# A change to a kernel

A Trainium2 kernel in raw Bass. Each change is traced through the code before it is run; then its result is given, and at the end why.

## The inputs

From the reference program:

~~~python
kernel_name = 'mk_lm_tower_d1_tok_ids1024_r4_ac8eb6'
~~~

The reference program's inputs, by name, type and shape:

~~~text
x: int32 [2, 2048]
L0_tok_emb: float32 [8000, 256]
L0_tok_wq: float32 [256, 256]
L0_tok_bq: float32 [256]
L0_tok_wk: float32 [256, 256]
L0_tok_bk: float32 [256]
L0_tok_wv: float32 [256, 256]
L0_tok_bv: float32 [256]
L0_tok_wo: float32 [256, 256]
L0_tok_bo: float32 [256]
L0_attn_f_in_w: float32 [1024, 256]
L0_attn_f_conv_w: float32 [512, 4]
L0_attn_f_conv_b: float32 [512]
L0_attn_f_xproj_w: float32 [48, 512]
L0_attn_f_dt_w: float32 [512, 16]
L0_attn_f_dt_b: float32 [512]
L0_attn_f_A_log: float32 [512, 16]
L0_attn_f_D: float32 [512]
L0_attn_f_out_w: float32 [256, 512]
L0_attn_b_in_w: float32 [1024, 256]
L0_attn_b_conv_w: float32 [512, 4]
L0_attn_b_conv_b: float32 [512]
L0_attn_b_xproj_w: float32 [48, 512]
L0_attn_b_dt_w: float32 [512, 16]
L0_attn_b_dt_b: float32 [512]
L0_attn_b_A_log: float32 [512, 16]
L0_attn_b_D: float32 [512]
L0_attn_b_out_w: float32 [256, 512]
L0_ffn_U1: float32 [256, 64]
L0_ffn_V1: float32 [64, 1024]
L0_ffn_b1: float32 [1024]
L0_ffn_U2: float32 [1024, 64]
L0_ffn_V2: float32 [64, 256]
L0_ffn_b2: float32 [256]
~~~

## The kernel

This version passes the check below. Parts that the changes do not touch are left out, as marked.

~~~python
import concourse.bass as bass
from concourse import mybir
from contextlib import ExitStack, contextmanager
import numpy as np
FP32 = mybir.dt.float32
BF16 = mybir.dt.bfloat16
I32 = mybir.dt.int32
U32 = mybir.dt.uint32
ALU = mybir.AluOpType
ACT = mybir.ActivationFunctionType
AX = mybir.AxisListType
P = 128
B, S, D = 2, 2048, 256
T = B * S
VOCAB = 8000
H, DK = 16, 16
HG = 4
G = B * H // HG
PARTS = 3
Q_PART = [0, 0, 1, 1, 0, 2, 1]
K_PART = [0, 1, 0, 1, 2, 0, 2]
KQ = DK * len(Q_PART)
KQM = KQ + PARTS
CH = 512
NC = S // CH
NT = S // P
KD = D // P
VW = 32
LN_EPS = 1e-5
DI, DS, DC, R = 512, 16, 4, 16
ND = DI // P
X_DT, X_B, X_C = 0, 32, 64
XPW = X_C + DS
FF, RK = 1024, 64
TWO_BF16_ONES = float(np.array([0x3F803F80], np.uint32).view(np.float32)[0])
ONE = 1
@contextmanager
def semaphores(nc):
    taken = []
    def sem(name, start=ONE):
        taken.append(nc.alloc_semaphore(name=name))
        if start:
            nc.sync.sem_inc(taken[-1], start)
        return taken[-1]
    yield sem
    nc.clear_and_free_semaphores(taken)
    nc.all_engine_barrier()
def identity(pool, tile, cleared, done):
    pool.memset(tile, 0.0).then_inc(cleared, 1)
    pool.wait_ge(cleared, ONE + 1)
    pool.affine_select(out=tile, in_=tile, compare_op=ALU.not_equal, fill=1.0, base=0,
                       pattern=[[-1, tile.shape[1]]], channel_multiplier=1).then_inc(done, 1)
def embed_and_project(nc, sem, x, emb, weights, biases, q_scr, k_scr, v_all):
    with ExitStack() as ctx:
        def sb(name, shape, dt):
            return ctx.enter_context(nc.sbuf_tensor(name, shape, dt))
        def pb(name, shape, dt):
            return ctx.enter_context(nc.psum_tensor(name, shape, dt))
        ident = sb("p_ident", [P, P], FP32)
# ... lines 60 to 62 left out
        NI = T // P
# ... lines 64 to 89 left out
        def chunks(eng):
            with eng.Fori(0, B) as b:
                with eng.Fori(0, NC // 2) as j:
                    for buf in range(2):
                        yield b, j * 2 + buf, b * NC + j * 2 + buf, buf
# ... lines 95 to 114 left out
            def _(pool):
                identity(nc.gpsimd, ident[:, :], cleared, ident_ok)
                for b, c, n, buf in chunks(pool):
                    pool.wait_ge(rows_free, ONE + n + 1)
                    pool.wait_ge(ids_ok, ONE + 1)
                    nc.gpsimd.tensor_copy(ids_c[:, buf], ids_t[:, bass.ds(n * 4, 4)]).then_inc(ids_copied, 1)
                    pool.wait_ge(ids_copied, ONE + n + 1)
                    pool.nop(nofuse=True)
                    for t in range(4):
                        nc.gpsimd.indirect_dma_start(
                            rows[:, buf, t], None, emb,
                            bass.IndirectOffsetOnAxis(ids_c[:, buf, t:t + 1], 0)).then_inc(rows_in[buf], 16)
# ... lines 127 to 160 left out
            def _(act):
                act.wait_ge(w_in, ONE + 96)
                for b, c, n, buf in chunks(act):
                    act.wait_ge(ht_ps, ONE + n + 1)
                    nc.scalar.activation(hT[:, buf], ps_t[:, :, :], ACT.Copy).then_inc(ht_ok, 1)
                    for a in range(2):
                        act.wait_ge(mm_done[a], ONE + n + 1)
                        act.wait_ge(parts_ok[a], ONE + n)
                        for m in range(KD):
                            nc.scalar.activation(full[a][:, m], ps_qk[a][:, m], ACT.Identity,
                                                 bias=b_col[a][:, m:m + 1]).then_inc(full_ok[a], 1)
# ... lines 172 to 207 left out
    win = sb("w_in", [P, 2, 2 * DI // P, D], FP32)
# ... lines 209 to 231 left out
    def load(eng):
        for z, w in enumerate(dirs):
            eng.dma_start(win[:, z], w["in_w"].rearrange("(m p) k -> p m k", p=P)).then_inc(loaded, 16)
            eng.dma_start(xp[:, z], w["xproj_w"]).then_inc(loaded, 16)
            eng.dma_start(dtw[:, z], w["dt_w"].rearrange("(k p) r -> p k r", p=P)).then_inc(loaded, 16)
            eng.dma_start(ow[:, z], w["out_w"].rearrange("(m p) k -> p m k", p=P)).then_inc(loaded, 16)
    def clear():
        nc.gpsimd.memset(xp_t[:, :, :, :], 0.0).then_inc(pads_ok, 1)
    def transpose(pe, i):
        src, rows, cols, _ = blocks[i]
        if i == 0:
            pe.wait_ge(loaded, ONE + 8 * 16)
        if i >= len(banks):
            pe.wait_ge(copied, ONE + i - len(banks) + 1)
        nc.tensor.transpose(banks[i % len(banks)][0:cols, 0:rows], src, ident[0:rows, 0:rows]).then_inc(transposed, 1)
    def copy(act, i):
        _, rows, cols, dsts = blocks[i]
        if i == 0:
            act.wait_ge(pads_ok, ONE + 1)
        act.wait_ge(transposed, ONE + i + 1)
        for dst, a, b in dsts:
            last = nc.scalar.activation(dst, banks[i % len(banks)][0:cols, a:b], ACT.Copy)
        last.then_inc(copied, 1)
    def store(eng):
        eng.wait_ge(copied, ONE + len(blocks))
        for z in range(2):
            eng.dma_start(win_scr[z].rearrange("(k p) m -> p k m", p=P), win_t[:, z]).then_inc(stored, 16)
            eng.dma_start(xp_scr[z], xp_t[:, z]).then_inc(stored, 16)
            eng.dma_start(dtw_scr[z], dtw_t[:, z]).then_inc(stored, 16)
            eng.dma_start(ow_scr[z], ow_t[:, z]).then_inc(stored, 16)
    return load, clear, transpose, copy, store, len(blocks), copied, stored
def attention(nc, sem, q_scr, k_scr, v_all, o_scr, weights):
    with ExitStack() as ctx:
        def sb(name, shape, dt):
            return ctx.enter_context(nc.sbuf_tensor(name, shape, dt))
        def pb(name, shape, dt):
            return ctx.enter_context(nc.psum_tensor(name, shape, dt))
# ... lines 269 to 273 left out
        ident = sb("a_ident", [P, P], BF16)
        NM = HG * NC
# ... lines 276 to 302 left out
        BLK = NM * NC
        AHEAD = 2
        NEG = 15
        ITEMS = BLK + 1
        def item(i):
            return i if i < NEG else i + 1
        def bank(i):
            return ps_m[:, item(i) % 3]
        ps_n = ps_m[0:PARTS * NM, NEG % 3].bitcast(BF16)[:, 0:P]
        def groups(eng, body):
            with eng.Fori(0, (G - 2) // 2) as i:
                for buf in range(2):
                    body(i * 2 + buf, buf, False)
            body(G - 2, 0, False)
            body(G - 1, 1, True)
        def groups_first(eng, body):
            body(0, 0, True, False)
            with eng.Fori(0, (G - 2) // 2) as i:
                body(i * 2 + 1, 1, False, False)
                body(i * 2 + 2, 0, False, False)
            body(G - 1, 1, False, True)
        with nc.Block() as block:
# ... lines 325 to 339 left out
                def store_neg(m, buf, c):
                    sp.wait_ge(neg_t, ONE + m + 1)
                    for i in range(PARTS):
                        dst = q_st[KQ + i:KQ + i + 1, buf, bass.ds(c, 1)].rearrange("a c h (s n) -> a (c h s) n", n=P)
                        sp.dma_start(dst, neg_rows[i * NM:(i + 1) * NM, :]).then_inc(neg_in, 16)
                    sp.wait_ge(neg_in, ONE + 16 * PARTS * (m + 1))
                    sp.nop(nofuse=True)
# ... lines 347 to 354 left out
                def store_out(g, c):
                    sp.wait_ge(o_copied, ONE + g * NC + c + 1)
                    for h in range(HG):
                        sp.dma_start(o_scr[bass.ds(g, 1), h, :, bass.ds(c * CH, CH)].rearrange("g r s -> (g r) s"),
                                     o_sb[h * VW:h * VW + DK + 1, :]).then_inc(o_stored, 16)
                def body(g, buf, last):
                    with sp.Fori(1, NC) as c:
                        store_neg(g * NC + c, buf, c)
                        store_out(g, c - 1)
                    if not last:
                        store_neg(g * NC + NC, 1 - buf, 0)
                    store_out(g, NC - 1)
                    if not last:
                        if not (isinstance(g, int) and g == G - 2):
                            sp.wait_ge(scored, ONE + (g + 1) * NC * NT * 2)
                            load(g + 2, buf)
# ... lines 371 to 382 left out
                def stage_v(g, buf):
                    pool.nop(nofuse=True)
                    nc.gpsimd.tensor_copy(
                        v_st[:, buf, :, :, 0:DK],
                        v_all.rearrange("p b g t (h d) -> p (b g) t h d", d=DK)[:, bass.ds(g, 1)]
                        .rearrange("p g t h d -> p (g t) h d")).then_inc(v_staged, 1)
# ... lines 389 to 404 left out
                def body(g, buf, last):
                    if not last:
                        pool.wait_ge(pv_done, ONE + g * NC * NT)
                        pool.nop(nofuse=True)
                        stage_v(g + 1, 1 - buf)
                    with pool.Fori(AHEAD, NC if last else NC + AHEAD) as c:
                        split(g * NC + c)
                groups(pool, body)
            @block.tensor
            def _(pe):
# ... lines 415 to 431 left out
                def transpose_neg(m, read):
                    pe.wait_ge(neg_split, ONE + m + 1)
                    pe.wait_ge(m_maxed, ONE + read)
                    pe.nop(nofuse=True)
                    nc.tensor.transpose(ps_n, neg_parts[:, :, :].rearrange("p a m -> p (a m)"),
                                        ident[:, :]).then_inc(neg_ps, 1)
                def values(buf, t):
                    for h in range(HG):
                        last = nc.tensor.matmul(ps_o[h * VW:(h + 1) * VW, :], v_st[:, buf, t, h],
                                                probs[:, t % 2, h], start=t == 0, stop=t == NT - 1)
                    last.then_inc(pv_done, 1)
# ... lines 443 to 446 left out
                    def maximum():
                        nonlocal taken
                        if m_buf is not None:
                            loads = 16 * len(Q_PART) * (g + (3 if buf else 2)) if m_buf != buf else None
                            max_blocks(e + AHEAD, m_buf, m_c, taken, taken + 1, loads)
                            taken += 1
# ... lines 453 to 477 left out
                PER_BLOCK = 2
                W_BLOCKS = w_count // PER_BLOCK
# ... lines 480 to 506 left out
            def _(act):
                def copy_neg(m):
                    act.wait_ge(neg_ps, ONE + m + 1)
                    act.wait_ge(neg_in, ONE + 16 * PARTS * m)
                    nc.scalar.activation(neg_rows[:, :], ps_n, ACT.Copy).then_inc(neg_t, 1)
                def copy_out(e):
                    act.wait_ge(pv_done, ONE + NT * e)
                    act.wait_ge(o_stored, ONE + 16 * HG * (e - 1))
                    nc.scalar.activation(o_sb[:, :], ps_o[:, :], ACT.Copy).then_inc(o_copied, 1)
                def chunk(g, c, first, with_neg):
                    e = g * NC + c
                    for t in range(NT):
                        if t >= 1 or not first:
                            act.wait_ge(pv_done, ONE + e * NT + t - 1)
                        for half in range(2):
                            if with_neg and t == 3 and half == 1:
                                copy_neg(e + 1)
                            act.wait_ge(scored, ONE + e * NT * 2 + t * 2 + half + 1)
                            nc.scalar.activation(probs[:, t % 2, 2 * half:2 * half + 2], ps_s[half][:, :, :], ACT.Exp,
                                                 scale=float(DK) ** -0.5).then_inc(exped, 1)
                        if t == 0 and not first:
                            copy_out(e)
# ... lines 529 to 534 left out
                def body(g, buf, first, last):
                    chunk(g, 0, first, True)
                    with act.Fori(1, NC - 1 if last else NC) as c:
                        chunk(g, c, False, True)
                    if last:
                        chunk(g, NC - 1, False, False)
# ... lines 541 to 544 left out
            def _(dve):
                def maxima(m):
                    for i in range(BLK):
                        dve.wait_ge(m_scored, ONE + m * BLK + i + 1)
                        if i == 0:
                            dve.wait_ge(neg_ok, ONE + m)
                        nc.vector.reduce_max(mx[:, i // NC, i % NC:i % NC + 1], bank(i), AX.X).then_inc(m_maxed, 1)
                    dve.wait_ge(m_maxed, ONE + m * BLK + BLK + 2)
                    dve.wait_ge(neg_split, ONE + m)
                    nc.vector.reduce_max(neg[:, :], mx[:, :, :], AX.X, negate=True).then_inc(neg_ok, 1)
                for buf in range(2):
                    nc.vector.memset(k_st[96:128, buf].rearrange("p h s -> p (h s)").bitcast(FP32),
                                     TWO_BF16_ONES).then_inc(ones_ok, 1)
                dve.sem_inc(m_maxed, 2)
                with dve.Fori(0, G * NC) as m:
                    maxima(m)
def normalize(nc, dve, h, stats, mv, std, rstd, xn, sems, n):
    step, mv_ok, std_ok, xn_ok = sems
    for t in range(4):
        last = nc.vector.bn_stats(stats[:, t], h[:, t])
# ... lines 565 to 568 left out
        last = nc.vector.bn_aggr(mv[:, t], stats[:, t])
# ... lines 570 to 574 left out
        last = nc.vector.tensor_scalar(xn[:, t], h[:, t], mv[:, t, 0:1], rstd[:, t:t + 1], ALU.subtract, ALU.mult)
    last.then_inc(xn_ok, 1)
def batch_chunks(eng):
    with eng.Fori(0, B) as b:
        with eng.Fori(0, NC // 2) as j:
            for buf in range(2):
                yield b, j * 2 + buf, b * NC + j * 2 + buf, buf
def in_steps(eng, begin, finish):
    chunks = T // CH
    begin(0, 0)
    with eng.Fori(0, chunks // 2 - 1) as i:
        for buf in (1, 0):
            n = 2 * i + 2 - buf
            begin(n, buf)
            finish(n - 1, 1 - buf)
    begin(chunks - 1, 1)
    finish(chunks - 2, 0)
    finish(chunks - 1, 1)
def attention_out(nc, sem, o_scr, inv_scr, wo, bo, h_scr, xn_scr):
    with ExitStack() as ctx:
        def sb(name, shape, dt):
            return ctx.enter_context(nc.sbuf_tensor(name, shape, dt))
        def pb(name, shape, dt):
            return ctx.enter_context(nc.psum_tensor(name, shape, dt))
        ident = sb("o_ident", [P, P], FP32)
# ... lines 600 to 607 left out
        xn = sb("o_xn", [P, 2, 4, D], FP32)
# ... lines 609 to 617 left out
        inv_ok, on_ok, h_ps, h_ok = sem("o_inv_ok"), sem("o_on_ok"), sem("o_h_ps"), sem("o_h_ok")
# ... lines 619 to 622 left out
        with nc.Block() as block:
# ... lines 624 to 642 left out
            def _(pool):
                identity(nc.gpsimd, ident[:, :], cleared, ident_ok)
                nc.gpsimd.memset(eps[:, :], LN_EPS).then_inc(eps_ok, 1)
            @block.tensor
            def _(pe):
                pe.wait_ge(w_in, ONE + 32)
                pe.wait_ge(ident_ok, ONE + 1)
                def transposes(n, buf):
                    pe.wait_ge(xn_ok, ONE + n + 1)
                    pe.wait_ge(t_ok, ONE + n - buf)
                    for t in range(4):
                        for k in range(KD):
                            last = nc.tensor.transpose(ps_t[:, buf, k, t * P:(t + 1) * P], xn[:, buf, t, k * P:(k + 1) * P],
                                                       ident[:, :])
                    last.then_inc(t_ps, 1)
                def project(n, buf):
                    pe.wait_ge(on_ok, ONE + n + 1)
                    pe.wait_ge(h_ok, ONE + n - buf)
                    for t in range(4):
                        for k in range(KD):
                            last = nc.tensor.matmul(ps_h[:, buf, t], o_n[:, buf, k, t * P:(t + 1) * P], w[:, k],
                                                    start=k == 0, stop=k == KD - 1)
                    last.then_inc(h_ps, 1)
                in_steps(pe, project, transposes)
            @block.scalar
            def _(act):
# ... lines 669 to 676 left out
                for b, c, n, buf in batch_chunks(act):
# ... lines 678 to 680 left out
                    act.wait_ge(x_stored[buf], ONE + (n - buf) * 8)
                    nc.scalar.activation(xt[:, buf], ps_t[:, buf], ACT.Copy).then_inc(t_ok, 1)
                    act.dma_start(h_scr[bass.ds(n * 4, 4)].rearrange("t p d -> p t d"), h[:, buf]).then_inc(h_stored[buf], 16)
                    act.wait_ge(t_ok, ONE + n + 1)
# ... lines 685 to 690 left out
            def _(dve):
                def scale(n, buf):
                    dve.wait_ge(in_ok[buf], ONE + (n - buf) * 32 + 64)
                    dve.wait_ge(h_ps, ONE + n - buf)
                    nc.vector.tensor_tensor(o_n[:, buf], o_in[:, buf], inv[:, buf], ALU.mult).then_inc(on_ok, 1)
                def norm(n, buf):
                    dve.wait_ge(h_ps, ONE + n + 1)
                    dve.wait_ge(h_stored[buf], ONE + (n - buf) * 8)
                    nc.vector.tensor_tensor(h[:, buf], ps_h[:, buf], bias[:, None, :].to_broadcast([P, 4, D]),
                                            ALU.add).then_inc(h_ok, 1)
                    dve.wait_ge(h_ok, ONE + n + 1)
                    dve.wait_ge(t_ps, ONE + n - buf)
                    normalize(nc, dve, h[:, buf], stats, mv, std[:, :], rstd[:, :], xn[:, buf], (step, mv_ok, std_ok, xn_ok), n)
                dve.wait_ge(sums_in, ONE + 16 * NC)
                nc.vector.reciprocal(sums[:, :], sums[:, :]).then_inc(inv_ok, 1)
                dve.wait_ge(w_in, ONE + 32)
                in_steps(dve, scale, norm)
NX = 2
NA = 2
TILES = ND * DS
NTB = CH // P
NDA, NHS, NG, NDB = 5, 8, 4, 3
LAG = 4
X_DT, X_B, X_C = 0, 32, 64
XPW = X_C + DS
CQ = 4
CAP = 20.0
def mamba(nc, sem, dirs, win_scr, xp_scr, dtw_scr, xn_scr, y_scr, c_scr):
    with ExitStack() as ctx:
        def sb(name, shape, dt):
            return ctx.enter_context(nc.sbuf_tensor("m_" + name, shape, dt))
        def pb(name, shape, dt):
            return ctx.enter_context(nc.psum_tensor("m_" + name, shape, dt))
        def s_(name):
            return sem("m_" + name, 0)
        STEPS = 2 * B * NC
        LAST = STEPS * TILES
        def where(s):
            z, b, p = s // (B * NC), s // NC % B, s % NC
            return z, b, p, (NC - 1 - p if z else p)
        ident = sb("ident", [P, P], FP32)
        win = sb("win", [P, 2, KD, 2 * DI], FP32)
        wxp = sb("wxp", [P, 2, ND, XPW], FP32)
        wdt = sb("wdt", [R, 2, DI], FP32)
        conv_w = sb("conv_w", [P, 2, ND, DC], FP32)
        cols = sb("cols", [P, 2, 3, ND], FP32)
        a_cur = sb("a_cur", [P, 2, ND, DS], FP32)
        taps = sb("taps", [P, 2, ND, DC, P], FP32)
        skips = sb("skips", [P, 2, ND, P], FP32)
        xn = sb("xn", [P, 2, KD, CH], FP32)
# ... lines 741 to 743 left out
        proj = sb("proj", [XPW, 2, CH], FP32)
        bt = sb("bt", [P, 2, NTB, DS], FP32)
        delta = sb("delta", [P, 2, ND, CH], FP32)
        du = sb("du", [P, ND, CH], FP32)
        dut = sb("dut", [P, 2, NTB, DI], FP32)
        cb = sb("cb", [P, 2, CQ, CH], FP32)
        db = sb("db", [P, NDB, NTB, P], FP32)
        da = sb("da", [P, NDA, CH], FP32)
        hs = sb("hs", [P, NHS, CH], FP32)
        g = sb("g", [P, NG, CH], FP32)
        carry = sb("carry", [P, DS, ND], FP32)
        ps_y = pb("ps_y", [P, ND, CH], FP32)
        ps_x = pb("ps_x", [P, NX, CH], FP32)
        ps_a = pb("ps_a", [P, NA, CH], FP32)
        cleared, ident_ok = sem("m_cleared"), sem("m_ident_ok")
        w_in, win_in, xn_in = s_("w_in"), s_("win_in"), [s_("xn_in0"), s_("xn_in1")]
        taps_ok, a_exp, a_ok = s_("taps_ok"), s_("a_exp"), s_("a_ok")
        filled, taken, conved = s_("filled"), s_("taken"), s_("conved")
        z_ok, x_ok, delta_ok, du_ok = s_("z_ok"), s_("x_ok"), s_("delta_ok"), s_("du_ok")
        capped, e_ok, ln_ok = s_("capped"), s_("e_ok"), s_("ln_ok")
        c_out, c_in = s_("c_out"), [s_("c_in0"), s_("c_in1")]
        db_ok, da_ok, bu_ps, h_ok, carry_ok = s_("db_ok"), s_("da_ok"), s_("bu_ps"), s_("h_ok"), s_("carry_ok")
        g_ok, summed, y_ok = s_("g_ok"), s_("summed"), s_("y_ok")
        stored = [s_("stored0"), s_("stored1")]
        XH, CONV, PROJ, BT, DELTA, Z, DUT = 0, 4, 8, 9, 10, 14, 18
        FILLS = 22
        TAKES = FILLS - 2 * ND
        def takes(s, j):
            return s * TAKES + (j if j < CONV else j - ND if j < DELTA else j - 2 * ND) + 1
        def evacuated(eng, f):
            s, j = divmod(f, FILLS)
            if CONV <= j < PROJ:
                eng.wait_ge(conved, s * ND + j - CONV + 1)
            elif DELTA <= j < Z:
                eng.wait_ge(delta_ok, s * ND + j - DELTA + 1)
            else:
                eng.wait_ge(taken, takes(s, j))
        PE_AT = {1: XH, 3: XH + 1, 5: XH + 2, 7: XH + 3,
                 9: CONV, 12: CONV + 1, 15: CONV + 2, 18: CONV + 3,
# ... lines 783 to 785 left out
        SILU, SOFTPLUS = FILLS, FILLS + 1
        ACT_AT = {4: XH, 6: XH + 1, 8: XH + 2, 10: XH + 3,
# ... lines 788 to 790 left out
        JOIN = FILLS
        DVE_AT = {11: CONV, 14: CONV + 1, 17: CONV + 2, 20: CONV + 3,
                  30: DELTA, 31: DELTA + 1, 35: JOIN, 36: JOIN + 1,
                  39: DELTA + 2, 40: DELTA + 3, 44: JOIN + 2, 45: JOIN + 3}
        DU_AT = 44
        GATE_AT = 2
        with nc.Block() as block:
            @block.sync
            def _(sp):
                def load_xn(s):
                    z, b, p, c = where(s)
                    if s >= 2:
                        sp.wait_ge(filled, (s - 2) * FILLS + Z + ND)
                    sp.dma_start(xn[:, s % 2], xn_scr[b, :, c * CH:(c + 1) * CH].rearrange("(k p) s -> p k s", p=P)
                                 ).then_inc(xn_in[s % 2], 16)
                def store_c(s):
                    sp.wait_ge(taken, takes(s, PROJ))
                    sp.dma_start(c_scr[s % 2], proj[X_C:X_C + DS, s % 2]).then_inc(c_out, 16)
                def load_c(s, h):
                    n = s * (DS // CQ) + h
                    if n >= 2:
                        sp.wait_ge(g_ok, (n - 1) * CQ * ND)
                    if h == 0:
                        sp.wait_ge(c_out, 16 * (s + 1))
                    sp.dma_start(cb[:, n % 2], c_scr[s % 2, h * CQ:(h + 1) * CQ].partition_broadcast(P)).then_inc(c_in[n % 2], 16)
                def store_y(s):
                    z, b, p, c = where(s)
                    sp.wait_ge(y_ok, (s + 1) * ND)
                    sp.dma_start(y_scr[z][b, :, c * CH:(c + 1) * CH].rearrange("(k p) s -> p k s", p=P), zs[:, s % 2]
                                 ).then_inc(stored[s % 2], 16)
                load_xn(0)
                for z, w in enumerate(dirs):
                    for half in range(2):
                        sp.dma_start(win[:, z, :, half * DI:(half + 1) * DI],
                                     win_scr[z][:, half * DI:(half + 1) * DI].rearrange("(k p) m -> p k m", p=P)).then_inc(win_in, 16)
                    sp.dma_start(conv_w[:, z], w["conv_w"].rearrange("(k p) c -> p k c", p=P)).then_inc(w_in, 16)
                    for i, name in enumerate(("conv_b", "dt_b", "D")):
                        sp.dma_start(cols[:, z, i], w[name].rearrange("(k p) -> p k", p=P),
                                     allow_slow_non_contiguous=True).then_inc(w_in, 16)
                    sp.dma_start(a_cur[:, z], w["A_log"].rearrange("(k p) n -> p k n", p=P)).then_inc(w_in, 16)
                    sp.dma_start(wxp[:, z], xp_scr[z]).then_inc(w_in, 16)
# ... lines 832 to 835 left out
                for s in range(STEPS):
                    load_c(s, 1)
                    if s > 0:
                        store_y(s - 1)
                    if s + 2 < STEPS:
                        load_xn(s + 2)
                    load_c(s, 2)
                    load_c(s, 3)
                    if s + 1 < STEPS:
                        store_c(s + 1)
                        load_c(s + 1, 0)
                store_y(STEPS - 1)
                for q in range(2):
                    sp.wait_ge(stored[q], 16 * STEPS // 2)
            @block.gpsimd
            def _(pool):
                identity(nc.gpsimd, ident[:, :], cleared, ident_ok)
                def make_du(s):
                    pool.wait_ge(delta_ok, (s + 1) * ND)
                    pool.wait_ge(x_ok, s + 1)
                    if s:
                        pool.wait_ge(filled, s * FILLS)
                    for dt in range(ND):
                        last = nc.gpsimd.tensor_tensor(du[:, dt], delta[:, s % 2, dt], xc[:, s % 2, dt], ALU.mult)
                    last.then_inc(du_ok, 1)
                make_du(0)
                for t in range(LAST):
# ... lines 863 to 867 left out
                    if t >= NG:
                        pool.wait_ge(summed, t - NG + 1)
                    pool.wait_ge(h_ok, t + 1)
                    nc.gpsimd.tensor_tensor(g[:, t % NG], hs[:, t % NHS], cb[:, quarter % 2, n % CQ], ALU.mult).then_inc(g_ok, 1)
                    if k == DU_AT and s + 1 < STEPS:
                        make_du(s + 1)
            @block.tensor
            def _(pe):
                def fill(s, j):
                    z, b, p, c = where(s)
                    q, f = s % 2, s * FILLS + j
                    bank = ps_a[:, f % NA]
                    if f >= NA:
                        evacuated(pe, f - NA)
                    if j < CONV or Z <= j < DUT:
                        if j == XH:
                            pe.wait_ge(xn_in[q], 16 * (s // 2 + 1))
                        m = j if j < CONV else ND + j - Z
                        for k in range(KD):
                            last = nc.tensor.matmul(bank, win[:, z, k, m * P:(m + 1) * P], xn[:, q, k], start=k == 0, stop=k == KD - 1)
                    elif j < PROJ:
                        dt = j - CONV
                        if dt == 0:
                            pe.wait_ge(taps_ok, 2 * z + 1)
                            pe.wait_ge(taken, takes(s, XH + ND - 1))
                        nc.tensor.matmul(bank, taps[:, z, dt, DC - 1], xh[:, q, dt], start=True, stop=False)
                        for tap in range(DC - 1):
# ... lines 895 to 907 left out
                    elif j == BT:
                        pe.wait_ge(taken, takes(s, PROJ))
                        for tb in range(NTB):
                            last = nc.tensor.transpose(bank[:, tb * DS:(tb + 1) * DS], proj[X_B:X_B + DS, q, tb * P:(tb + 1) * P],
# ... lines 912 to 915 left out
                    else:
# ... lines 917 to 919 left out
                        for dt in range(ND):
                            last = nc.tensor.transpose(bank[:, dt * P:(dt + 1) * P], du[:, dt, tb * P:(tb + 1) * P], ident[:, :])
                    last.then_inc(filled, 1)
                def inject(t):
                    s, k = divmod(t, TILES)
                    n, i = divmod(k, ND)
                    if k == 0:
                        pe.wait_ge(taken, (s + 1) * TAKES)
                    if i == 0:
                        pe.wait_ge(db_ok, s * DS + n + 1)
                    if t >= NX:
                        pe.wait_ge(h_ok, t - NX + 1)
                    for tb in range(NTB):
                        last = nc.tensor.matmul(ps_x[:, t % NX, tb * P:(tb + 1) * P], dut[:, s % 2, tb, i * P:(i + 1) * P],
                                                db[:, (s * DS + n) % NDB, tb], start=True, stop=True)
                    last.then_inc(bu_ps, 1)
                def add(t):
                    s, k = divmod(t, TILES)
                    n, i = divmod(k, ND)
                    if n == 0 and s:
                        pe.wait_ge(y_ok, (s - 1) * ND + i + 1)
                    pe.wait_ge(g_ok, t + 1)
                    nc.tensor.matmul(ps_y[:, i], ident[:, :], g[:, t % NG], start=n == 0, stop=n == DS - 1).then_inc(summed, 1)
                    if n == 1:
                        nc.tensor.matmul(ps_y[:, i], skips[:, where(s)[0], i], xc[:, s % 2, i], start=False, stop=False)
                pe.wait_ge(win_in, 16 * 4)
                pe.wait_ge(w_in, 16 * 14)
                pe.wait_ge(ident_ok, ONE + 1)
                pe.wait_ge(taps_ok, 2)
                for j in range(FILLS):
                    fill(0, j)
                for t in range(LAST + LAG):
# ... lines 952 to 959 left out
            def _(act):
                def take(s, j):
                    z, b, p, c = where(s)
                    q, f = s % 2, s * FILLS + j
                    bank = ps_a[:, f % NA]
                    act.wait_ge(filled, f + 1)
                    if j < CONV:
                        if s >= 2 and j == XH:
                            act.wait_ge(filled, (s - 1) * FILLS + CONV + ND)
                        nc.scalar.activation(xh[:, q, j], bank, ACT.Copy).then_inc(taken, 1)
                    elif j == PROJ:
                        if s >= 2:
                            act.wait_ge(c_out, 16 * (s - 1))
                        nc.scalar.activation(proj[:, q], bank[0:XPW], ACT.Copy).then_inc(taken, 1)
                    elif j == BT:
                        nc.scalar.activation(bt[:, q].rearrange("p t n -> p (t n)"), bank[:, 0:NTB * DS], ACT.Copy).then_inc(taken, 1)
                    elif j < DUT:
                        if s >= 2 and j == Z:
                            act.wait_ge(stored[q], 16 * (s // 2))
                        nc.scalar.activation(zs[:, q, j - Z], bank, ACT.Copy).then_inc(taken, 1)
                    else:
                        if s >= 2 and j == DUT:
                            act.wait_ge(bu_ps, (s - 1) * TILES)
                        nc.scalar.activation(dut[:, q, j - DUT], bank, ACT.Copy).then_inc(taken, 1)
                def silu_x(s):
                    act.wait_ge(conved, (s + 1) * ND)
                    nc.scalar.activation(xc[:, s % 2], xc[:, s % 2], ACT.Silu).then_inc(x_ok, 1)
                def silu_z(s):
                    act.wait_ge(taken, takes(s, Z + ND - 1))
                    nc.scalar.activation(zs[:, s % 2], zs[:, s % 2], ACT.Silu).then_inc(z_ok, 1)
                def softplus(s, half):
                    dts = slice(half * 2, half * 2 + 2)
                    act.wait_ge(capped, s * ND + half * 2 + 2)
                    nc.scalar.activation(delta[:, s % 2, dts], delta[:, s % 2, dts], ACT.Exp).then_inc(e_ok, 1)
                    act.wait_ge(e_ok, s * 2 + half + 1)
                    nc.scalar.activation(delta[:, s % 2, dts], delta[:, s % 2, dts], ACT.Ln, bias=1.0).then_inc(ln_ok, 1)
                def stage_a(s, j):
                    if j == SILU:
                        silu_x(s)
                        if s:
                            silu_z(s - 1)
                        nc.scalar.preload_act_table_set("natural_log_exp_and_others")
                    elif j >= SOFTPLUS:
                        softplus(s, j - SOFTPLUS)
                    else:
                        take(s, j)
                act.wait_ge(w_in, 16 * 14)
                nc.scalar.activation(a_cur[:, :], a_cur[:, :], ACT.Exp).then_inc(a_exp, 1)
                act.wait_ge(a_exp, 1)
                nc.scalar.activation(a_cur[:, :], a_cur[:, :], ACT.Copy, scale=-1.0).then_inc(a_ok, 1)
                for k in sorted(ACT_AT):
                    stage_a(0, ACT_AT[k])
                act.wait_ge(a_ok, 1)
                for t in range(LAST):
                    s, k = divmod(t, TILES)
                    n, i = divmod(k, ND)
                    z, q = where(s)[0], s % 2
                    if k == 0:
                        act.wait_ge(taken, takes(s, BT))
                        act.wait_ge(delta_ok, (s + 1) * ND)
                    if i == 0:
                        m = s * DS + n
                        if m >= NDB:
                            act.wait_ge(bu_ps, (m - NDB + 1) * ND)
                        for tb in range(NTB):
                            last = nc.scalar.activation(db[:, m % NDB, tb], ident[:, :], ACT.Copy, scale=bt[:, q, tb, n:n + 1])
                        last.then_inc(db_ok, 1)
                    if t >= NDA:
                        act.wait_ge(h_ok, t - NDA + 1)
                    nc.scalar.activation(da[:, t % NDA], delta[:, q, i], ACT.Exp, scale=a_cur[:, z, i, n:n + 1]).then_inc(da_ok, 1)
                    if s + 1 < STEPS and k in ACT_AT:
                        stage_a(s + 1, ACT_AT[k])
                    if t == LAST - TILES // 2:
# ... lines 1033 to 1035 left out
            def _(dve):
                def take_conv(s, j):
                    z, b, p, c = where(s)
                    q, f = s % 2, s * FILLS + j
                    if s >= 2 and j == CONV:
                        dve.wait_ge(summed, (s - 1) * TILES)
                    dve.wait_ge(filled, f + 1)
                    nc.vector.tensor_scalar(xc[:, q, j - CONV], ps_a[:, f % NA], cols[:, z, 0, j - CONV:j - CONV + 1], None, ALU.add
                                            ).then_inc(conved, 1)
                def cap(s, dt):
                    q, f = s % 2, s * FILLS + DELTA + dt
                    if s >= 2 and dt == 0:
                        dve.wait_ge(du_ok, s - 1)
                    dve.wait_ge(filled, f + 1)
                    nc.vector.tensor_scalar(delta[:, q, dt], ps_a[:, f % NA], cols[:, where(s)[0], 1, dt:dt + 1], CAP, ALU.add, ALU.min
                                            ).then_inc(capped, 1)
                def join(s, dt):
                    q, f = s % 2, s * FILLS + DELTA + dt
                    dve.wait_ge(ln_ok, s * 2 + dt // 2 + 1)
                    nc.vector.scalar_tensor_tensor(out=delta[:, q, dt], in0=ps_a[:, f % NA], scalar=cols[:, where(s)[0], 1, dt:dt + 1],
                                                   in1=delta[:, q, dt], op0=ALU.add, op1=ALU.max).then_inc(delta_ok, 1)
                def stage_a(s, j):
                    if j >= JOIN:
                        join(s, j - JOIN)
                    elif j >= DELTA:
                        cap(s, j - DELTA)
                    else:
                        take_conv(s, j)
                def gate(s, i):
                    dve.wait_ge(z_ok, s + 1)
                    dve.wait_ge(summed, s * TILES + (DS - 1) * ND + i + 1)
                    nc.vector.tensor_tensor(zs[:, s % 2, i], ps_y[:, i], zs[:, s % 2, i], ALU.mult).then_inc(y_ok, 1)
                dve.wait_ge(w_in, 16 * 14)
# ... lines 1069 to 1079 left out
                for t in range(LAST):
# ... lines 1081 to 1085 left out
                    if t >= NHS:
                        dve.wait_ge(g_ok, t - NHS + 1)
                    if p and i == 0:
                        dve.wait_ge(carry_ok, (s // NC * (NC - 1) + p - 1) * DS + n + 1)
                    dve.wait_ge(da_ok, t + 1)
                    dve.wait_ge(bu_ps, t + 1)
                    nc.vector.tensor_tensor_scan(hs[:, t % NHS, rev], da[:, t % NDA, rev], ps_x[:, t % NX, rev],
                                                 carry[:, n, i:i + 1] if p else 0.0, ALU.mult, ALU.add).then_inc(h_ok, 1)
                    if i == ND - 1 and p < NC - 1:
                        first = t % NHS - (ND - 1)
                        dve.wait_ge(h_ok, t + 1)
                        nc.vector.reduce_max(carry[:, n, :], hs[:, first:first + ND, end:end + 1], AX.X).then_inc(carry_ok, 1)
                    if s and k in range(GATE_AT, GATE_AT + ND):
                        gate(s - 1, k - GATE_AT)
# ... lines 1100 to 1103 left out
def mamba_out_and_ffn(nc, sem, y_scr, ow_scr, h_scr, u1, v1, b1, u2, v2, b2, out):
    NF = FF // P
    NY = 2 * DI // P
    NCH = T // CH
    with ExitStack() as ctx:
        def sb(name, shape, dt):
            return ctx.enter_context(nc.sbuf_tensor("ffn_" + name, shape, dt))
        def pb(name, shape, dt):
            return ctx.enter_context(nc.psum_tensor("ffn_" + name, shape, dt))
        ident = sb("ident", [P, P], FP32)
# ... lines 1114 to 1123 left out
        xn = sb("xn", [P, 2, 4, D], FP32)
# ... lines 1125 to 1135 left out
        ps_pq = pb("ps_pq", [RK, CH], FP32)
        def s_(name, start=ONE):
            return sem("ffn_" + name, start)
        w_in, cleared, ident_ok, eps_ok = s_("w_in"), s_("cleared"), s_("ident_ok"), s_("eps_ok")
        wo_in = s_("wo_in")
        y_in = [s_("y_in0"), s_("y_in1")]
        h_ps, h_ok = s_("h_ps"), s_("h_ok")
# ... lines 1143 to 1147 left out
        def chunks(eng, body):
            with eng.Fori(0, NCH // 2 - 1) as i:
                for buf in range(2):
                    body(2 * i + buf, buf, False)
            body(NCH - 2, 0, False)
            body(NCH - 1, 1, True)
        with nc.Block() as block:
            @block.sync
            def _(sp):
                for z in range(2):
                    sp.dma_start(wo[:, z * ND:(z + 1) * ND], ow_scr[z]).then_inc(wo_in, 16)
                for b, c, n, buf in batch_chunks(sp):
                    sp.wait_ge(h_ps, ONE + n - buf)
                    sp.wait_ge(hb_ok, ONE + n - buf)
                    for z in range(2):
                        sp.dma_start(y[:, buf, z * ND:(z + 1) * ND],
                                     y_scr[z, bass.ds(b, 1), :, bass.ds(c * CH, CH)].rearrange("b (k p) s -> p (b k) s", p=P)
                                     ).then_inc(y_in[buf], 16)
                    sp.dma_start(h[:, buf], h_scr[bass.ds(n * 4, 4)].rearrange("t p d -> p t d")).then_inc(y_in[buf], 16)
            @block.gpsimd
            def _(pool):
                identity(nc.gpsimd, ident[:, :], cleared, ident_ok)
                nc.gpsimd.memset(eps[:, :], LN_EPS).then_inc(eps_ok, 1)
            @block.tensor
            def _(pe):
                def project(n, buf):
                    pe.wait_ge(y_in[buf], ONE + (n - buf) * 24 + 48)
                    pe.wait_ge(h_ok, ONE + n)
                    for t in range(4):
                        for k in range(NY):
                            last = nc.tensor.matmul(ps_h[:, t], y[:, buf, k, t * P:(t + 1) * P], wo[:, k],
                                                    start=k == 0, stop=k == NY - 1)
                    last.then_inc(h_ps, 1)
                def transposes(n, buf):
                    pe.wait_ge(xn_ok, ONE + n + 1)
                    pe.wait_ge(t_ok, ONE + n)
                    for t in range(4):
                        for k in range(KD):
                            last = nc.tensor.transpose(ps_t[:, k, t * P:(t + 1) * P], xn[:, buf, t, k * P:(k + 1) * P], ident[:, :])
                    last.then_inc(t_ps, 1)
                def body(n, buf, last_chunk):
# ... lines 1189 to 1197 left out
                    def down(k):
                        pe.wait_ge(g_ok, ONE + n * NF + k + 3)
                        return nc.tensor.matmul(ps_pq[:, :], wu2[:, k], hid[:, buf, k], start=k == 0, stop=k == NF - 1)
# ... lines 1201 to 1208 left out
                    if not last_chunk:
                        transposes(n + 1, 1 - buf)
                        pe.wait_ge(h_ok, ONE + n + 2)
                    pe.wait_ge(q_ok, ONE + n + 1)
                    for t in range(4):
# ... lines 1214 to 1222 left out
            def _(act):
                def root(n):
                    act.wait_ge(mv_ok, ONE + n + 1)
                    nc.scalar.activation(std[:, :], mv[:, :, 1], ACT.Sqrt, bias=eps[:, :]).then_inc(std_ok, 1)
                def copy_t(n):
                    act.wait_ge(t_ps, ONE + n + 1)
                    nc.scalar.activation(xt[:, :, :], ps_t[:, :, :], ACT.Copy).then_inc(t_ok, 1)
                def body(n, buf, last_chunk):
                    act.wait_ge(p_ps, ONE + n + 1)
                    nc.scalar.activation(pt[:, :], ps_pq[:, :], ACT.Copy).then_inc(p_ok, 1)
                    for m in range(NF):
                        if m == ROOT_AT and not last_chunk:
# ... lines 1235 to 1238 left out
                    act.wait_ge(q_ps, ONE + n + 1)
                    nc.scalar.activation(qt[:, :], ps_pq[:, :], ACT.Copy).then_inc(q_ok, 1)
                    if not last_chunk:
                        copy_t(n + 1)
                    act.wait_ge(res_ok, ONE + n + 1)
                    act.dma_start(out[bass.ds(n * 4, 4)].rearrange("t p d -> p t d"), res[:, buf]).then_inc(stored[buf], 16)
                ROOT_AT = 3
                act.dma_start(bias2[:, :], b2.partition_broadcast(P)).then_inc(w_in, 16)
                act.dma_start(wu1[:, :, :], u1.rearrange("(k p) r -> p k r", p=P)).then_inc(w_in, 16)
                act.dma_start(bias1[:, :], b1.rearrange("(k p) -> p k", p=P), allow_slow_non_contiguous=True).then_inc(w_in, 16)
                act.dma_start(wv1[:, :], v1).then_inc(w_in, 16)
                act.dma_start(wu2[:, :, :], u2.rearrange("(k p) r -> p k r", p=P)).then_inc(w_in, 16)
# ... lines 1251 to 1260 left out
            def _(dve):
                def norm(n, buf):
                    dve.wait_ge(h_ps, ONE + n + 1)
                    dve.wait_ge(y_in[buf], ONE + (n - buf) * 24 + 48)
                    nc.vector.tensor_tensor(h[:, buf], ps_h[:, :, :], h[:, buf], ALU.add).then_inc(h_ok, 1)
                    dve.wait_ge(h_ok, ONE + n + 1)
                    normalize(nc, dve, h[:, buf], stats, mv, std[:, :], rstd[:, :], xn[:, buf], (step, mv_ok, std_ok, xn_ok), n)
                    dve.wait_ge(stored[buf], ONE + (n - buf) * 8)
                    nc.vector.tensor_tensor(res[:, buf], h[:, buf], bias2[:, None, :].to_broadcast([P, 4, D]),
                                            ALU.add).then_inc(hb_ok, 1)
                def finish(n, buf):
                    dve.wait_ge(hb_ok, ONE + n + 1)
                    dve.wait_ge(o_ps, ONE + n + 1)
                    nc.vector.tensor_tensor(res[:, buf], ps_h[:, :, :], res[:, buf], ALU.add).then_inc(res_ok, 1)
                def body(n, buf, last_chunk):
                    if not last_chunk:
                        norm(n + 1, 1 - buf)
                    finish(n, buf)
# ... lines 1279 to 1281 left out
def lm_tower(nc, a, out):
    def scratch(name, shape, dt):
        return nc.dram_tensor(name, shape, dt, kind="Internal").ap()
# ... lines 1285 to 1291 left out
    win_scr = scratch("win_scr", [2, D, 2 * DI], FP32)
# ... lines 1293 to 1298 left out
    with nc.sbuf_tensor("v_all", [P, B, H // HG, NT, HG * DK], FP32) as v_all:
# ... lines 1300 to 1312 left out
def kernel(**inputs):
# ... lines 1314 to 1317 left out
    for name, value in inputs.items():
        value = np.ascontiguousarray(value)
        arrays[f"in_{name}_dram"] = value
        args[name] = nc.dram_tensor(f"in_{name}_dram", value.shape, mybir.dt.from_np(value.dtype), kind="ExternalInput").ap()
    out = nc.dram_tensor("out_0_dram", (B, S, D), FP32, kind="ExternalOutput").ap()
# ... lines 1323 to 1326 left out
~~~

## The check

Each version is built for the chip and then run in the instruction-level simulator with its race detector on. The run must end, and the outputs must be finite and agree with the reference within bounds. A version can fail by a data race, a semaphore race, a deadlock, NaN or inf, wrong values, a read of memory that it has not written, or a refusal by the build. The simulator fills memory that was never written with NaN and refuses most reads of bytes that still belong to an earlier tile.

## Change 1, to the kernel above

~~~diff
--- before.py
+++ after.py
@@ -709,11 +709,11 @@
 NA = 2
 TILES = ND * DS
 NTB = CH // P
-NDA, NHS, NG, NDB = 5, 8, 4, 3
+NDA, NHS, NG, NBU = 5, 8, 4, 3
 LAG = 4
 X_DT, X_B, X_C = 0, 32, 64
 XPW = X_C + DS
-CQ = 4
+CQ = 2
 CAP = 20.0
 def mamba(nc, sem, dirs, win_scr, xp_scr, dtw_scr, xn_scr, y_scr, c_scr):
     with ExitStack() as ctx:
@@ -729,7 +729,7 @@
             z, b, p = s // (B * NC), s // NC % B, s % NC
             return z, b, p, (NC - 1 - p if z else p)
         ident = sb("ident", [P, P], FP32)
-        win = sb("win", [P, 2, KD, 2 * DI], FP32)
+        win = sb("win", [P, KD, 2 * DI], FP32)
         wxp = sb("wxp", [P, 2, ND, XPW], FP32)
         wdt = sb("wdt", [R, 2, DI], FP32)
         conv_w = sb("conv_w", [P, 2, ND, DC], FP32)
@@ -747,7 +747,7 @@
         du = sb("du", [P, ND, CH], FP32)
         dut = sb("dut", [P, 2, NTB, DI], FP32)
         cb = sb("cb", [P, 2, CQ, CH], FP32)
-        db = sb("db", [P, NDB, NTB, P], FP32)
+        bu = sb("bu", [P, NBU, NTB, DI], FP32)
         da = sb("da", [P, NDA, CH], FP32)
         hs = sb("hs", [P, NHS, CH], FP32)
         g = sb("g", [P, NG, CH], FP32)
@@ -762,7 +762,7 @@
         z_ok, x_ok, delta_ok, du_ok = s_("z_ok"), s_("x_ok"), s_("delta_ok"), s_("du_ok")
         capped, e_ok, ln_ok = s_("capped"), s_("e_ok"), s_("ln_ok")
         c_out, c_in = s_("c_out"), [s_("c_in0"), s_("c_in1")]
-        db_ok, da_ok, bu_ps, h_ok, carry_ok = s_("db_ok"), s_("da_ok"), s_("bu_ps"), s_("h_ok"), s_("carry_ok")
+        bt_ok, da_ok, bu_ps, h_ok, carry_ok = s_("bt_ok"), s_("da_ok"), s_("bu_ps"), s_("h_ok"), s_("carry_ok")
         g_ok, summed, y_ok = s_("g_ok"), s_("summed"), s_("y_ok")
         stored = [s_("stored0"), s_("stored1")]
         XH, CONV, PROJ, BT, DELTA, Z, DUT = 0, 4, 8, 9, 10, 14, 18
@@ -803,6 +803,12 @@
                         sp.wait_ge(filled, (s - 2) * FILLS + Z + ND)
                     sp.dma_start(xn[:, s % 2], xn_scr[b, :, c * CH:(c + 1) * CH].rearrange("(k p) s -> p k s", p=P)
                                  ).then_inc(xn_in[s % 2], 16)
+                def load_win(z):
+                    if z:
+                        sp.wait_ge(filled, (STEPS // 2 - 1) * FILLS + Z + ND)
+                    for half in range(2):
+                        sp.dma_start(win[:, :, half * DI:(half + 1) * DI],
+                                     win_scr[z][:, half * DI:(half + 1) * DI].rearrange("(k p) m -> p k m", p=P)).then_inc(win_in, 16)
                 def store_c(s):
                     sp.wait_ge(taken, takes(s, PROJ))
                     sp.dma_start(c_scr[s % 2], proj[X_C:X_C + DS, s % 2]).then_inc(c_out, 16)
@@ -819,10 +825,8 @@
                     sp.dma_start(y_scr[z][b, :, c * CH:(c + 1) * CH].rearrange("(k p) s -> p k s", p=P), zs[:, s % 2]
                                  ).then_inc(stored[s % 2], 16)
                 load_xn(0)
+                load_win(0)
                 for z, w in enumerate(dirs):
-                    for half in range(2):
-                        sp.dma_start(win[:, z, :, half * DI:(half + 1) * DI],
-                                     win_scr[z][:, half * DI:(half + 1) * DI].rearrange("(k p) m -> p k m", p=P)).then_inc(win_in, 16)
                     sp.dma_start(conv_w[:, z], w["conv_w"].rearrange("(k p) c -> p k c", p=P)).then_inc(w_in, 16)
                     for i, name in enumerate(("conv_b", "dt_b", "D")):
                         sp.dma_start(cols[:, z, i], w[name].rearrange("(k p) -> p k", p=P),
@@ -839,10 +843,13 @@
                         store_y(s - 1)
                     if s + 2 < STEPS:
                         load_xn(s + 2)
-                    load_c(s, 2)
-                    load_c(s, 3)
+                    if s == STEPS // 2 - 1:
+                        load_win(1)
+                    for h in range(2, DS // CQ):
+                        load_c(s, h)
+                        if h == 4 and s + 1 < STEPS:
+                            store_c(s + 1)
                     if s + 1 < STEPS:
-                        store_c(s + 1)
                         load_c(s + 1, 0)
                 store_y(STEPS - 1)
                 for q in range(2):
@@ -882,9 +889,10 @@
                     if j < CONV or Z <= j < DUT:
                         if j == XH:
                             pe.wait_ge(xn_in[q], 16 * (s // 2 + 1))
+                            pe.wait_ge(win_in, 16 * 2 * (z + 1))
                         m = j if j < CONV else ND + j - Z
                         for k in range(KD):
-                            last = nc.tensor.matmul(bank, win[:, z, k, m * P:(m + 1) * P], xn[:, q, k], start=k == 0, stop=k == KD - 1)
+                            last = nc.tensor.matmul(bank, win[:, k, m * P:(m + 1) * P], xn[:, q, k], start=k == 0, stop=k == KD - 1)
                     elif j < PROJ:
                         dt = j - CONV
                         if dt == 0:
@@ -923,15 +931,12 @@
                 def inject(t):
                     s, k = divmod(t, TILES)
                     n, i = divmod(k, ND)
-                    if k == 0:
-                        pe.wait_ge(taken, (s + 1) * TAKES)
-                    if i == 0:
-                        pe.wait_ge(db_ok, s * DS + n + 1)
+                    pe.wait_ge(bt_ok, (s * DS + n + 1) * NTB)
                     if t >= NX:
                         pe.wait_ge(h_ok, t - NX + 1)
                     for tb in range(NTB):
-                        last = nc.tensor.matmul(ps_x[:, t % NX, tb * P:(tb + 1) * P], dut[:, s % 2, tb, i * P:(i + 1) * P],
-                                                db[:, (s * DS + n) % NDB, tb], start=True, stop=True)
+                        last = nc.tensor.transpose(ps_x[:, t % NX, tb * P:(tb + 1) * P],
+                                                   bu[:, (s * DS + n) % NBU, tb, i * P:(i + 1) * P], ident[:, :])
                     last.then_inc(bu_ps, 1)
                 def add(t):
                     s, k = divmod(t, TILES)
@@ -942,7 +947,6 @@
                     nc.tensor.matmul(ps_y[:, i], ident[:, :], g[:, t % NG], start=n == 0, stop=n == DS - 1).then_inc(summed, 1)
                     if n == 1:
                         nc.tensor.matmul(ps_y[:, i], skips[:, where(s)[0], i], xc[:, s % 2, i], start=False, stop=False)
-                pe.wait_ge(win_in, 16 * 4)
                 pe.wait_ge(w_in, 16 * 14)
                 pe.wait_ge(ident_ok, ONE + 1)
                 pe.wait_ge(taps_ok, 2)
@@ -978,8 +982,6 @@
                             act.wait_ge(stored[q], 16 * (s // 2))
                         nc.scalar.activation(zs[:, q, j - Z], bank, ACT.Copy).then_inc(taken, 1)
                     else:
-                        if s >= 2 and j == DUT:
-                            act.wait_ge(bu_ps, (s - 1) * TILES)
                         nc.scalar.activation(dut[:, q, j - DUT], bank, ACT.Copy).then_inc(taken, 1)
                 def silu_x(s):
                     act.wait_ge(conved, (s + 1) * ND)
@@ -1009,21 +1011,24 @@
                 nc.scalar.activation(a_cur[:, :], a_cur[:, :], ACT.Copy, scale=-1.0).then_inc(a_ok, 1)
                 for k in sorted(ACT_AT):
                     stage_a(0, ACT_AT[k])
+                def turn(m, tb):
+                    s, n = divmod(m, DS)
+                    if n == 0 and tb == 0:
+                        act.wait_ge(taken, (s + 1) * TAKES)
+                    if m >= NBU:
+                        act.wait_ge(bu_ps, (m - NBU + 1) * ND)
+                    nc.scalar.activation(bu[:, m % NBU, tb], dut[:, s % 2, tb], ACT.Copy, scale=bt[:, s % 2, tb, n:n + 1]).then_inc(bt_ok, 1)
                 act.wait_ge(a_ok, 1)
+                for tb in range(NTB):
+                    turn(0, tb)
                 for t in range(LAST):
                     s, k = divmod(t, TILES)
                     n, i = divmod(k, ND)
                     z, q = where(s)[0], s % 2
                     if k == 0:
-                        act.wait_ge(taken, takes(s, BT))
                         act.wait_ge(delta_ok, (s + 1) * ND)
-                    if i == 0:
-                        m = s * DS + n
-                        if m >= NDB:
-                            act.wait_ge(bu_ps, (m - NDB + 1) * ND)
-                        for tb in range(NTB):
-                            last = nc.scalar.activation(db[:, m % NDB, tb], ident[:, :], ACT.Copy, scale=bt[:, q, tb, n:n + 1])
-                        last.then_inc(db_ok, 1)
+                    if s * DS + n + 1 < STEPS * DS:
+                        turn(s * DS + n + 1, i)
                     if t >= NDA:
                         act.wait_ge(h_ok, t - NDA + 1)
                     nc.scalar.activation(da[:, t % NDA], delta[:, q, i], ACT.Exp, scale=a_cur[:, z, i, n:n + 1]).then_inc(da_ok, 1)
~~~

### Trace

1. Hunks in diff order.
 - Constants: `NDB` becomes `NBU` (still 3); `CQ` goes from 4 to 2.
 - `win` loses its direction axis, becoming `[P, KD, 2 * DI]`.
 - `db` [P,3,4,128] becomes `bu` [P,3,4,512].
 - Semaphore `db_ok` becomes `bt_ok`.
 - New `load_win(z)` on the sync queue waits on `filled`; the loads of both directions leave the setup loop.
 - The sync main loop gains `load_win(1)` at s = 7, loops `load_c` over h = 2..7, and moves `store_c(s + 1)` to after h == 4.
 - `fill` waits on `win_in` at `XH` and indexes the single `win`; the global `win_in` wait goes.
 - `inject` uses transposes of `bu` instead of matmuls with `db`.
 - `take` loses its `bu_ps` wait for `DUT`.
 - ACT gains `turn`, one group ahead, in place of the `db` diagonals.

2. Arithmetic of `bu`. `turn` writes `dut[time, d] * bt[time, n]`, with time on partitions and a [P,1] scale. The transpose of a 128-column slice gives [d, time] in `ps_x`, the same product as before. Both sides are fp32, each output lies in one 2 KiB bank, and only PE writes PSUM. The operands are legal: ACT reads and writes SBUF.

3. Space. `win` saves 8192 bytes per partition, `cb` saves 8192, and `bu` adds 24576 - 6144 = 18432. Net growth is 2048 bytes. Three tensors (lines 741 to 743) are left out, so the total cannot be formed; growth is small.

4. Does `bu` get reused safely? Slot m % 3 is rewritten after `bu_ps >= (m - 2) * 4`, which is all four injections of m - 3. For m = 3, the value is 4, so group 0 is finished. `inject` waits `bt_ok >= (m + 1) * 4`, all four `turn` calls of m. Progress: at group m - 1 the `bu_ps` wait of `turn` needs only injections up to group m - 3, so no cycle appears here.

5. Is the removed `DUT` wait needed? `dut` is now read only by ACT in `turn`, and ACT also writes it; the `bu_ps` waits of later `turn` calls, for injections that had waited for `bt_ok`, order the reads before the overwrite. The read after the write is guarded by `taken >= (s + 1) * TAKES` at n == 0. That wait falls at k = 60 of the preceding step, so takes placed at k >= 60 would matter; the rest of `ACT_AT` is left out, and nothing is concluded from it.

6. The C rows. With CQ = 2, a quarter lasts 8 tiles. `load_c(s, h)` waits `g_ok >= (n - 1) * 8`, the end of quarter n - 2, which owned the same slot. For n = 2 that is 8; for s = 1, h = 1 (n = 9) it is 64. The consumer's `quarter` lines are left out. `store_c(s + 1)` now follows a wait of 64s + 24, by which time the loads of step s - 1 have been consumed, so `c_scr[(s + 1) % 2]` is free. `load_c(s + 1, 0)` still comes after the store.

7. Is `win` overwritten too early? `load_win(1)` waits `filled >= 7 * 22 + 18 = 172`, after the last Z fill of step 7, the last reader of direction 0. The overwrite is ordered. The first direction is also covered: `load_win(0)` posts 32 and `fill(0, XH)` waits for 32.

8. Is it issued early enough? STEPS = 16 and direction 1 starts at s = 8. Step 8's fills are made during step 7. `fill(8, XH)` waits `win_in >= 16 * 2 * 2 = 64`, which only `load_win(1)` can supply. On the sync queue in iteration s = 7 the order is `load_c(7, 1)`, `store_y(6)`, `load_xn(9)`, `load_win(1)`. `store_y(6)` waits `y_ok >= 7 * 4 = 28`, which the sync engine must pass first.

9. Who brings `y_ok` to 28? Each `gate` adds 1, so the 28th is `gate(6, 3)`. DVE calls it at `k in range(GATE_AT, GATE_AT + ND)`, that is k = 2..5, so i = 3 falls at k = 5 of step 7, t = 453. It stands after that trip's scan, which waits `da_ok >= 454`, the decay of tile 453 from ACT.

10. Can ACT produce tile 453? ACT at t = 452 (k = 4) issues its Exp, then meets `ACT_AT = {4: XH, ...}` and calls `stage_a(8, XH)`. That is `take(8, 0)`, with f = 176, waiting `filled >= 177`. The count 177 is reached by `fill(8, XH)`, which needs `win_in >= 64`. ACT therefore cannot reach t = 453 before direction 1's weights arrive.

11. The cycle is: sync at `store_y(6)` for `y_ok` 28; DVE at t = 453 for `da_ok` 454; ACT at t = 452 for `filled` 177; PE in `fill(8, XH)` for `win_in` 64; and `load_win(1)` behind sync's wait. Could the left-out PE loop order avoid it? No: wherever PE places that fill, it cannot pass the `win_in` wait. If the printed `PE_AT` key 1 is taken from t, PE itself also stops at t = 449, with sums only up to tile 445, while `gate(6, 3)` needs tile 447.

12. Did the old code have this chain? Both directions were loaded before the loop and PE waited `win_in >= 64` once, so step 8 depended on no store. `load_xn(s + 2)` sits behind the same `store_y`, but serves fills a full step later; the new load serves fills of the current step. That difference is what makes the ring.

13. Weighing: buffer reuse, the transpose and the C rows close on their printed waits; space and the late `ACT_AT` entries remain uncertain but uncalled for. The ring in step 11 does not depend on timing and comes in the eighth of sixteen steps, before any output is complete. The forecast is a deadlock.

Verdict before the run: it deadlocks (chance of passing: 4 in 100).

### Result

The version deadlocked.

~~~text
DeadlockException: Deadlock detected!
simulate(): machine quiescent with 14 timeline(s) still parked — deadlock:
  Core 0: PE waits for SP, SP waits for DVE, DVE waits for PE.
  The program has branches, so an instruction said to be still to come may never run.
  Core 0: PE is stuck at I-18306 (Matmult, kernel.py:895): m_win_in (Sem103) is 32 and must be >= 64. SP I-10362 (DMACopy, kernel.py:810) would add 16, but comes 2 instructions after I-10358, where SP is stuck; 1 more instruction would add to it.
  Core 0: SP is stuck at I-10358 (DMACopy, kernel.py:825): m_y_ok (Sem129) is 24 and must be >= 28. DVE I-30967 (TensorTensor, kernel.py:1072) would add 1, but comes 2 instructions after I-30964, where DVE is stuck; 39 more instructions would add to it.
  Core 0: DVE is stuck at I-30964 (TensorScalarPtr, kernel.py:1097): m_bu_ps (Sem124) is 450 and must be >= 451. PE I-18313 (Matmult, kernel.py:938) would add 1, but comes 6 instructions after I-18306, where PE is stuck; 573 more instructions would add to it.
  Core 0: PL is stuck at I-12026 (EventSemaphore, just before kernel.py:878): m_summed (Sem128) is 446 and must be >= 447. PE I-18315 (Matmult, kernel.py:947) would add 1, but comes 7 instructions after I-18306, where PE is stuck; 577 more instructions would add to it.
  Core 0: ACT is stuck at I-25930 (EventSemaphore, just before kern
~~~

## Trying a fix

Step 11 found this ring. PE at line 895 holds `m_win_in` 32 of 64; SP at line 825 holds `m_y_ok` 24 of 28, before `load_win(1)`; DVE stops already at tile 450, on `m_bu_ps` 450 of 451. The load must precede `store_y(6)`.

~~~diff
--- before.py
+++ after.py
@@ -840,10 +840,10 @@
                 for s in range(STEPS):
                     load_c(s, 1)
+                    if s == STEPS // 2 - 1:
+                        load_win(1)
                     if s > 0:
                         store_y(s - 1)
                     if s + 2 < STEPS:
                         load_xn(s + 2)
-                    if s == STEPS // 2 - 1:
-                        load_win(1)
                     for h in range(2, DS // CQ):
                         load_c(s, h)
~~~

Ahead of the load, `load_c(7, 1)` needs only `g_ok` 448; Pool, stopped for `summed` 447, has already passed tile 449. The load's own wait, `filled` 172, stays and precedes `fill(8, XH)`, so no reader of direction 0 is overwritten. No count or space changes. Seven steps have exercised the `bu` and C rotations. The remaining risk is a fault special to direction 1 or a late race. Chance of passing: 90 in 100.

The patched version passed the check.

The run confirms the move for this check: both loads of `win` land, the second half finishes, and space holds, though nothing was run on a chip. The patch cures the ring. `load_win(1)` keeps its wait for `filled` 172, so nothing is loosened, and the change is kept whole. It gives up only the place behind `store_y(6)` and `load_xn(9)`. By the printed waits, ahead of `load_c(7, 1)` would do as well.

## Why change 1 failed

The deciding rule shows in the message, which places each missing increment behind the instruction where its queue is stuck: a queue issues nothing past an unmet wait. Before the change both directions were loaded ahead of the step loop, so no load that `win_in` counts stood behind a store. The same waits would never be met on a chip (not run); the Trainium skill's page on hangs names unsatisfiable semaphore waits as a usual cause.

The trace in hindsight. Step 8 decided it: the load stands behind `store_y(6)`, while the fills of step 8 need it during step 7.

Step 11 is false in "DVE at t = 453 for `da_ok` 454". DVE parked at t = 450, because PE stops first. The ring named by the message is PE, SP, DVE, and ACT is not a link of it, so "Step 11 found this ring" in the try holds only for its SP and PE links. Step 11's own fallback had PE right: t = 449, sums up to tile 445, matching `m_summed` 446.

Step 12's "step 8 depended on no store" holds only for the weights: `load_xn(8)` stands behind `store_y(5)`, and the Z take of step 8 waits `stored[0] >= 64`, which needs `store_y(6)`.

The placement of the PE fill in steps 8 and 11 rested on left-out loop lines; the message settles it. The patched version settles the doubts over space and the remaining `ACT_AT` entries for this check.

To carry over. When a preload becomes a reload inside a loop, list the waits ahead of it on its queue, and check that none needs work standing behind the first consumer of the reloaded data.
